# A change to a kernel

A Trainium2 kernel in raw Bass. Each change is traced through the code before it is run; then its result is given, and at the end why.

## The inputs

From the reference program:

~~~python
kernel_name = 'mk_decoder_preln_d1_seqx_r4_ae3bd0'
~~~

The reference program's inputs, by name, type and shape:

~~~text
x: float32 [8, 256, 256]
ctx_1024: float32 [8, 77, 256]
mask_BxSxS2_bk1: bool [8, 256, 77]
L0_attn_W_q: float32 [256, 256]
L0_attn_W_k: float32 [256, 256]
L0_attn_W_v: float32 [256, 256]
L0_attn_W_o: float32 [256, 256]
L0_xattn_W_Q: float32 [256, 1024]
L0_xattn_W_K: float32 [256, 1024]
L0_xattn_W_V: float32 [256, 1024]
L0_xattn_W_O: float32 [1024, 256]
L0_ffn_W_fc: float32 [1024, 256]
L0_ffn_b_fc: float32 [1024]
L0_ffn_A_fc: float32 [16, 256]
L0_ffn_B_fc: float32 [1024, 16]
L0_ffn_W_proj: float32 [256, 1024]
L0_ffn_b_proj: float32 [256]
L0_ffn_A_proj: float32 [16, 1024]
L0_ffn_B_proj: float32 [256, 16]
~~~

## The kernel

This version passes the check below. Parts that the changes do not touch are left out, as marked.

~~~python
from contextlib import ExitStack
import numpy as np
import concourse.bass as bass
from concourse import mybir
P = 128
F32 = mybir.dt.float32
F32R = mybir.dt.float32r
BF16 = mybir.dt.bfloat16
U8 = mybir.dt.uint8
ALU = mybir.AluOpType
ACT = mybir.ActivationFunctionType
AX_X = mybir.AxisListType.X
# ... lines 13 to 18 left out
def decoder_layer(nc, x, ctxT, mask, wqT, wkT, wvT, woT, wQT, wK, wV, wO, wfcT, bfc, Afc, BfcT,
# ... lines 20 to 23 left out
    H = 16
    DH = D // H
    HH = H // 2
# ... lines 27 to 30 left out
    DX = XD // H
# ... lines 32 to 35 left out
    QUAD = 4 * S2
    ROWS2 = H * S2
# ... lines 38 to 43 left out
    with ExitStack() as ctx:
        def sb(name, shape, dt=F32):
            return ctx.enter_context(nc.sbuf_tensor(name, shape, dt))
        def sem(name):
            return ctx.enter_context(nc.semaphore(name))
        bank = ctx.enter_context(nc.psum_tensor("banks", [P, 8, 512], F32))
        def halves(b, w=W):
            return bank[:, b, :].rearrange("p (a n) -> p a n", n=w)
        ident = sb("ident", [P, P])
        ident_bf = sb("ident_bf", [P, P], BF16)
# ... lines 54 to 80 left out
        rc_a = sb("rc_a", [P, QT, H])
        q_stack = sb("q_stack", [P, HH, T], F32R)
        k_stack = sb("k_stack", [P, HH, T], F32R)
        v_aug = sb("v_aug", [P, QT, H, 32])
# ... lines 85 to 139 left out
        trig_ld, const_ld, const_ok = sem("trig_ld"), sem("const_ld"), sem("const_ok")
# ... lines 141 to 160 left out
        s_ps, s_max = sem("s_ps"), sem("s_max")
# ... lines 162 to 222 left out
        def ck_low(b, k, g):
            at = slice(g % 2 * QUAD, (g % 2 + 1) * QUAD)
            if last_element(b):
                return (rot_f[k][:, 0:2 * QUAD] if g > 1 else stacks_f[k][:, ROWS2:ROWS2 + 2 * QUAD])[:, at]
# ... lines 227 to 238 left out
        def _(sp):
# ... lines 240 to 282 left out
            def stacks(n, half):
# ... lines 284 to 292 left out
                for w, (stack, pieces, one) in enumerate(((q_stack, 0, 2 * DH), (k_stack, DH, 0))):
                    rows = rot_dram[w].rearrange("c j (i g p) t -> p (c j i) g t", g=HH, p=2)
                    for p in range(2):
                        at = 64 * p + pieces
                        sp.dma_start(stack[at:at + 2 * DH, part, :].bitcast(F32),
                                     rows[p, :, part]).then_inc(stack_ld[half], 16)
                        at = 64 * p + one
                        sp.dma_start(stack[at:at + DH, part, :].bitcast(F32),
# ... lines 301 to 306 left out
            def shifts(a):
                sp.wait_ge(mT_ok, a + 1)
                sp.sem_inc(waited_sp, 1)
                for p in range(2):
                    sp.dma_start(q_stack[64 * p + SQ:64 * p + SX, :, :].bitcast(F32),
                                 mnegT[p * H:(p + 1) * H, :].bitcast(F32)).then_inc(shift_ld, 16)
# ... lines 313 to 414 left out
        def _(pool):
            pool.memset(ident[:], 0.0)
            pool.memset(causal_qk[:], 0.0).then_inc(const_ok, 1)
            pool.wait_ge(const_ok, 1)
            pool.affine_select(out=ident[:], in_=ident[:], compare_op=ALU.not_equal, fill=1.0, base=0,
                               pattern=[[-1, P]], channel_multiplier=1).then_inc(const_ok, 1)
            pool.affine_select(out=causal_qk[:, 1, :], in_=causal_qk[:, 1, :], compare_op=ALU.is_ge, fill=NEG, base=0,
                               pattern=[[-1, P]], channel_multiplier=1).then_inc(const_ok, 1)
            pool.wait_ge(const_ok, 2)
            pool.tensor_copy(ident_bf[:], ident[:]).then_inc(const_ok, 1)
            pool.memset(x2[:, 1, :], 0.0).then_inc(rows_zero, 1)
            pool.memset(half_a[:], -0.5)
            pool.memset(v_aug[:], 0.0).then_inc(const_ok, 1)
            pool.wait_ge(const_ok, 5)
            pool.memset(v_aug[:, :, :, DH:DH + 1], 1.0).then_inc(const_ok, 1)
            pool.memset(k_stack[:].bitcast(F32), 1.0).then_inc(const_ok, 1)
# ... lines 431 to 610 left out
        def _(pe):
# ... lines 612 to 617 left out
            def keys(m):
# ... lines 619 to 623 left out
                at = 3 + 2 * ((5 * m - 2) % 2) if m else 3
                for half in range(2):
                    for k in range(KD):
                        mm = product(bank[:, at + half, 0:HS], both(wk2, slice(None), k, slice(m * P, m * P + P)),
# ... lines 628 to 630 left out
            def fold(m, k):
# ... lines 632 to 636 left out
                for half in range(2):
                    if k == 0:
                        if m > 0:
                            pe.wait_ge(fold_ok[1], 2 * m - 1 + half)
                        at = 3 + 2 * ((5 * m + 1 + half) % 2)
                    else:
                        if half == 0:
                            pe.wait_ge(fold_ok[0], 2 * m + 2)
                        elif m + 1 < XM:
                            pe.wait_ge(kx_hi, m + 2)
                            pe.wait_ge(kx_lo, m + 2)
                        at = 3 + 2 * ((5 * m + 4 + half) % 2)
                    for first_, last_, i, j in ((True, False, 0, 0), (False, False, 0, 1), (False, True, 1, 0)):
                        for p in range(2):
                            rows = slice(64 * p, 64 * p + DX)
                            mm = pe.matmul(bank[:, at + p, 0:HS], wq2[i][rows, m, k * P:(k + 1) * P],
                                           kT[m % 2][j][rows, half * HS:(half + 1) * HS], start=first_, stop=last_,
                                           skip_group_check=True)
                    mm.then_inc(fold_ps, 1)
            def values2(t):
                if t == 0:
                    pe.wait_ge(w_lo[WV_W], 1)
                    for k in range(KD):
                        pe.wait_ge(fold_ok[k], 2 * XM)
                rows = min(P, NS - t * P)
                for half in range(2):
                    n = 2 * t + half
                    if n >= 4:
                        pe.wait_ge(vx_ok, n - 3)
                    for k in range(KD):
                        mm = product(bank[0:rows, 3 + n % 4, :], both(ctx_s, slice(None), k, slice(t * P, t * P + rows)),
                                     both(wfc, slice(None), k, slice(half * 512, (half + 1) * 512)),
                                     k == 0, k == KD - 1)
                    mm.then_inc(vx_ps, 1)
            def gather_largest(n):
                pe.wait_ge(wmax_ok[n], 1)
                if n == 0:
                    pe.wait_ge(lora_add, 4)
                pe.transpose(bank[0:32, 7, 0:P], wmax[:, n, 0:1].broadcast_to([P, 32]), ident[:]).then_inc(wmax_ps[n], 1)
            def spread_largest(n):
                pe.wait_ge(wmax_ok[n], 2)
                pe.transpose(bank[:, 7, 0:32], wmax[0:32, n, 1:2].broadcast_to([32, P]), ident[0:32, 0:32]).then_inc(wmax_ps[n], 1)
            def lora_down(c):
                if c == 0:
                    pe.wait_ge(wstep[1], 1)
                    pe.wait_ge(lora_ld, 16 * 2)
                    pe.wait_ge(lora_rows_ld, 16 * 5)
                else:
                    pe.wait_ge(lora_add, c)
                for j in range(2):
                    m = 2 * c + j
                    mm = pe.matmul(bank[:, 7, j * D:(j + 1) * D], lora_a[:, m * P:(m + 1) * P], x2[:, 1, :],
                                   start=True, stop=True)
                mm.then_inc(down_ps, 1)
            def transpose_a(a):
                if a == 0:
                    pe.wait_ge(const_ok, 7)
                pe.wait_ge(xn_a_ok, a + 1)
                if a == 1:
                    pe.wait_ge(trig, 2)
                if not (a < 2):
                    pe.wait_ge(att_ok, a - 1)
                for k in range(KD):
                    for q in range(QT):
                        mm = pe.transpose(bank[:, 1, k * T + q * P:k * T + (q + 1) * P],
                                          xn_a[:, q, k * P:(k + 1) * P], ident[:])
                mm.then_inc(xaT_ps, 1)
            def project(a, w):
                if w == 0:
                    pe.wait_ge(xaT_hi, a + 1)
                    pe.wait_ge(xaT_lo, a + 1)
                    if a == 0:
                        pe.wait_ge(w_lo[QKV_W], 1)
                    else:
                        pe.wait_ge(v_ok, a)
                for j in range(2):
                    for k in range(KD):
                        mm = product(halves(2 - w)[:, j, :],
                                     both(wqkv, slice(None), k, slice(w * D + j * P, w * D + (j + 1) * P)),
                                     both(xaT, slice(None), k), k == 0, k == KD - 1)
                mm.then_inc(qk_ps, 1)
            def project_v(a):
                pe.wait_ge(trig, 2 * a + 1)
                for q in range(QT):
                    for k in range(KD):
# ... lines 722 to 727 stand in the diff
                    pe.wait_ge(trig, 2 * rotated)
                    if a > 0:
                        pe.wait_ge(x1_ok, a)
                elif g == 1:
                    pe.wait_ge(v_ok, a + 1)
                    pe.wait_ge(s_max, H * a + 1)
                else:
                    if g == HH // 2:
                        pe.wait_ge(stack_ld[1], 16 * STACK_DMAS * (a + 1))
                    pe.wait_ge(s_max, H * a + 2 * g - 1)
                banks = ((2 * g) % 3, (2 * g + 1) % 3)
                for q in (1, 0):
                    for p in range(2):
                        rows = slice(64 * p, 64 * p + SQ)
                        keys_q = (q + 1) * P
                        mm = pe.matmul(halves(banks[p])[:, 1 - q, 0:keys_q], q_stack[rows, g, q * P:(q + 1) * P],
# ... lines 744 to 749 stand in the diff
                                      mneg_s[:, 1 - q].rearrange("p a c h -> p (a c h)").bitcast(F32), ident[:])
                mm.then_inc(mT_ps, 1)
            def shifted(a, g):
                if g == 0:
                    pe.wait_ge(shift_ld, 16 * 2 * (a + 1))
                ring, bk = shifted_banks(a, g)
                if g >= ring:
                    pe.wait_ge(p_ok, HH * a + g + 1 - ring)
                for k in (1, 0):
                    for p in range(2):
                        rows = slice(64 * p, 64 * p + SX)
                        mm = pe.matmul(halves(bk + p)[:, 1 - k, k * P:T], k_stack[rows, g, k * P:(k + 1) * P],
                                       q_stack[rows, g, k * P:T], start=(k == 1), stop=(k == 0), skip_group_check=True)
                mm.then_inc(st_ps, 1)
            def weigh(a, g):
                pe.wait_ge(causal_ok, HH * a + 2 * g + 2)
                if g == 0:
                    pe.wait_ge(v_ok, a + 1)
                if g == 2:
                    pe.wait_ge(u_ok, 2 * a + 1)
                dst = halves(2)[:, g % 2, :]
                for j in range(4):
                    pe.matmul(dst[32 * j:32 * j + 32, :], v_aug[:, 0, 4 * g + j, :],
                              probs[:, (4 * g + j) % 8, P:3 * P], start=True, stop=False, skip_group_check=True)
                for j in range(4):
                    mm = pe.matmul(dst[32 * j:32 * j + 32, P:T], v_aug[:, 1, 4 * g + j, :],
                                   probs[:, (4 * g + j) % 8, 0:P], start=False, stop=True, skip_group_check=True)
                mm.then_inc(pv_ps, 1)
            def turn_a(a):
                pe.wait_ge(u_ok, 2 * a + 2)
                for q in range(QT):
                    for g in range(4):
                        mm = pe.transpose(bank[:, q, g * P:(g + 1) * P], unnorm[:, g, q * P:(q + 1) * P], ident[:])
                mm.then_inc(ut_ps, 1)
            def turn_back_a(a):
                pe.wait_ge(att_ok, a + 1)
                for k in range(KD):
                    for q in range(QT):
                        mm = pe.transpose(bank[:, 0, k * T + q * P:k * T + (q + 1) * P],
                                          attn[:, q, k * P:(k + 1) * P], ident[:])
                mm.then_inc(atT_ps, 1)
            def output_a(a):
                pe.wait_ge(att_hi, a + 1)
                pe.wait_ge(att_lo, a + 1)
                if a == 0:
                    pe.wait_ge(w_lo[WO_W], 1)
                for q in range(QT):
                    for k in range(KD):
                        mm = product(halves(0)[:, q, :], both(attn_s, slice(None), k, slice(q * P, (q + 1) * P)),
                                     both(wo, slice(None), k), k == 0, k == KD - 1)
                mm.then_inc(o_ps, 1)
            def transpose_b(b, n):
                pe.wait_ge(xn_b_ok, norm_index(b, n) + 1)
                if n == 0 and b == 0:
                    pe.wait_ge(vx_ok, 2 * VT)
                elif n == 0 and not last_element(b):
                    pe.wait_ge(gl_ok, 4 * b - 3)
                elif n == 1 and last_element(b):
                    pe.wait_ge(y_ok, b)
                for k in range(KD):
                    for q in range(QT):
                        mm = pe.transpose(bank[:, turned_bank(b, n), k * T + q * P:k * T + (q + 1) * P],
                                          xn_b[:, q, k * P:(k + 1) * P], ident[:])
                mm.then_inc(xbT_ps, 1)
            def scores2(b, g):
                pe.wait_ge(ck_hi, 4 * b + g + 1)
                pe.wait_ge(ck_lo, 4 * b + g + 1)
                if g == 0:
                    pe.wait_ge(xbT_hi, norm_index(b, 0) + 1)
                    pe.wait_ge(xbT_lo, norm_index(b, 0) + 1)
                    pe.wait_ge(mask_ok, b + 1)
                    if not last_element(b):
                        pe.wait_ge(gl_ok, 4 * b)
                else:
                    pe.wait_ge(sub_ok, 4 * b + g)
                at = scores2_bank(b)
                for q in range(QT):
                    pe.matmul(bank[:, at + q, 0:QUAD], ident_bf[:], mask_bf[:, q].rearrange("p a s -> p (a s)"),
                              start=True, stop=False)
                for q in range(QT):
                    for k in range(KD):
                        mm = product(bank[:, at + q, 0:QUAD], both(normed(b), slice(None), k, slice(q * P, (q + 1) * P)),
                                     (ck_high(b, k, g), ck_low(b, k, g)), False, k == KD - 1)
                mm.then_inc(s2_ps, 1)
            def transpose2(b, g):
# ... lines 835 to 837 left out
                for c in range(2):
                    for p in range(2):
                        for q in range(QT):
                            at = (q * 4 + 2 * c + p) * S2
                            width = min(P, 8 * S2 - at)
                            mm = pe.transpose(bank[0:width, 5 + c, p * T + q * P:p * T + (q + 1) * P],
                                              sc2[g % 2].rearrange("p q a s -> p (q a s)")[:, at:at + width], ident[:])
                mm.then_inc(t2_ps, 1)
            def weigh2(b, g):
# ... lines 847 to 849 left out
                for c in range(2):
                    for j in range(4):
                        col = (2 * g + c) * P + 32 * j
                        mm = pe.matmul(halves(5)[32 * j:32 * j + 32, c, :], v2w[:, col:col + 32],
                                       cross_weights(b)[:, 2 * c + j // 2, :], start=True, stop=True, skip_group_check=True)
                mm.then_inc(c2_ps, 1)
            def output2(b, g):
# ... lines 857 to 864 left out
                for c in range(2):
                    m = 2 * g + c
                    for q in range(QT):
                        mm = product(halves(output2_bank(b))[:, q, :], both(c2, slice(None), c, slice(q * P, (q + 1) * P)),
                                     both(wo2, slice(None), m), m == 0 and q == 0, m == XM - 1,
                                     skip_group_check=True)
                mm.then_inc(o2_ps, 1)
            def narrow(b):
# ... lines 873 to 876 left out
                for k in range(KD):
                    for piece in range(2):
                        mm = pe.matmul(bank[:, 7, 0:T], up_a[:, k, :], normed(b)[piece][:, k, :],
                                       start=(k == 0 and piece == 0), stop=(k == KD - 1 and piece == 1))
                mm.then_inc(up_ps, 1)
            def hidden(b, g):
# ... lines 883 to 890 left out
                for c in range(2):
                    m = 2 * g + c
                    for k in range(KD):
                        for piece in range(2):
                            pe.matmul(halves(hidden_bank(b, g))[:, c, :], wfc[0][:, k, m * P:(m + 1) * P], normed(b)[piece][:, k, :],
                                      start=(c == 0 and k == 0 and piece == 0), stop=False, skip_group_check=True)
# ... lines 897 to 900 left out
                for c in range(2):
                    m = 2 * g + c
                    mm = pe.matmul(halves(hidden_bank(b, g))[:, c, :], up_b[:, m * P:(m + 1) * P], up_x[:], start=False, stop=True,
                                   skip_group_check=True)
                mm.then_inc(fc_ps, 1)
            def project_down(b, g):
# ... lines 907 to 909 left out
                for c in range(2):
                    m = 2 * g + c
                    for q in range(QT):
                        mm = product(halves(7)[:, q, :], both(hid, slice(None), m, slice(q * P, (q + 1) * P)),
                                     both(wpj, slice(None), m), m == 0 and q == 0, m == FM - 1,
                                     skip_group_check=True)
# ... lines 916 to 1207 left out
        def _(act):
# ... lines 1209 to 1215 left out
            def keys(m):
# ... lines 1217 to 1219 left out
                at = 3 + 2 * ((5 * m - 2) % 2) if m else 3
                copy(kT[m % 2][0].rearrange("p (h n) -> p h n", h=2), bank[:, at:at + 2, 0:HS], kx_hi)
            def fold(m, half):
# ... lines 1223 to 1226 left out
                at = 3 + 2 * ((5 * m + 1 + half) % 2)
                copy(folded(i, half), bank[:, at:at + 2, 0:HS].rearrange("p a (b s) -> p b a s", s=S2), fold_ok[0])
            def values2(t):
# ... lines 1230 to 1232 left out
                for half in range(2):
                    n = 2 * t + half
                    act.wait_ge(vx_ps, n + 1)
                    act.activation(v_stage[t][0:rows, half * 512:(half + 1) * 512], bank[0:rows, 3 + n % 4, :],
# ... lines 1237 to 1239 left out
            def xaT_part(a):
                act.wait_ge(xaT_ps, a + 1)
                act.wait_ge(v_ps, a)
                copy(xaT[0][:].rearrange("p k t -> p (k t)"), bank[:, 1, :], xaT_hi)
            def values(a):
                act.wait_ge(v_ps, a + 1)
                act.wait_ge(pv_ps, 4 * a)
                copy(v_aug[:, :, :, 0:DH], halves(2).rearrange("p q (h d) -> p q h d", h=H), v_ok)
# ... lines 1248 to 1252 left out
            def maxima(a):
                act.wait_ge(mT_ps, a + 1)
                act.wait_ge(shift_ld, 32 * a)
                copy(mnegT[:], bank[0:32, 0, 0:T], mT_ok)
            def exponentials(a, g, rotated):
# ... lines 1258 to 1266 left out
                act.activation(probs[:, n:n + 2, :], bank[:, bk:bk + 2, P:4 * P], ACT.Exp,
# ... lines 1268 to 1273 left out
            def attention_hi(a):
                act.wait_ge(atT_ps, a + 1)
                copy(attn_s[0].rearrange("p k t -> p (k t)"), bank[:, 0, :], att_hi)
            def xbT_part(b, n):
# ... lines 1278 to 1282 left out
                copy(normed(b)[0][:].rearrange("p k t -> p (k t)"), bank[:, turned_bank(b, n), :], xbT_hi)
# ... lines 1284 to 1294 left out
            def probabilities2(b, g):
# ... lines 1296 to 1302 left out
                copy(cross_weights(b).rearrange("p (c a) t -> p c (a t)", c=2), bank[:, 5:7, :], p2T_ok)
# ... lines 1304 to 1307 left out
            def narrow(b):
                act.wait_ge(up_ps, b + 1)
                act.wait_ge(fc_ps, 4 * b)
                copy(up_x[:], bank[:, 7, 0:T], up_hi)
# ... lines 1312 to 1545 left out
        def _(dve):
# ... lines 1547 to 1554 left out
            def largest_of_all(n):
                dve.wait_ge(wmax_ps[n], 1)
                dve.tensor_reduce(wmax[0:32, n, 1:2], bank[0:32, 7, 0:P], AX_X, ALU.max).then_inc(wmax_ok[n], 1)
            def scale(n, k):
                dve.wait_ge(wmax_ps[n], 2)
                dve.tensor_scalar(wscale[:, n:n + 1], bank[:, 7, 0:1], 1.0 / QMAX, None, ALU.mult).then_inc(wstep[n], 1)
# ... lines 1561 to 1589 left out
            def narrow_lo(b):
                dve.wait_ge(up_hi, b + 1)
                low(up_x[32:64, :], bank[32:64, 7, 0:T], up_x[32:64, :], up_lo)
            def add_lora(n, k, c):
# ... lines 1594 to 1596 left out
                dve.scalar_tensor_tensor(out=w, in0=bank[:, 7, :], scalar=LORA_SCALE, in1=w,
# ... lines 1598 to 1603 left out
            def keys(m):
                dve.wait_ge(kx_hi, m + 1)
                at = 3 + 2 * ((5 * m - 2) % 2) if m else 3
                low(kT[m % 2][1].rearrange("p (h n) -> p h n", h=2), bank[:, at:at + 2, 0:HS],
                    kT[m % 2][0].rearrange("p (h n) -> p h n", h=2), kx_lo)
            def fold(m, half):
# ... lines 1610 to 1613 left out
                at = 3 + 2 * ((5 * m + 4 + half) % 2)
                dve.tensor_copy(folded(i, half), bank[:, at:at + 2, 0:HS].rearrange("p a (b s) -> p b a s", s=S2)) \
# ... lines 1616 to 1645 left out
            def xaT_part(a):
                dve.wait_ge(xaT_hi, a + 1)
                low(xaT[1][:].rearrange("p k t -> p (k t)"), bank[:, 1, :],
# ... lines 1649 to 1664 left out
            def maxima(a, h):
                if h == 0:
                    dve.wait_ge(m_split, 2 * a)
                    if a == 0:
                        dve.wait_ge(const_ok, 3)
# ... lines 1670 to 1672 left out
                for q in (1, 0):
                    keys_q = (q + 1) * P
                    scores_q = bank[:, h % 3, (1 - q) * 2 * P:(1 - q) * 2 * P + keys_q]
# ... lines 1676 to 1679 left out
                last.then_inc(s_max, 1)
            def split_max(a):
                dve.wait_ge(s_max, H * a + H)
# ... lines 1683 to 1686 left out
            def attention(a):
                dve.wait_ge(ut_ps, a + 1)
                u = bank[:, 0:QT, :].rearrange("p q (h e) -> p q h e", h=H)
                dve.reciprocal(rc_a[:], u[:, :, :, DH]).then_inc(rca_ok, 1)
                dve.wait_ge(rca_ok, a + 1)
                for q in range(QT):
                    last = dve.tensor_tensor(attn[:, q, :].rearrange("p (h d) -> p h d", h=H), u[:, q, :, 0:DH],
                                             rc_a[:, q].rearrange("p h -> p h ()").broadcast_to([P, H, DH]), ALU.mult)
                last.then_inc(att_ok, 1)
            def attention_lo(a):
                dve.wait_ge(att_hi, a + 1)
                low(attn_s[1].rearrange("p k t -> p (k t)"), bank[:, 0, :],
# ... lines 1699 to 1718 left out
            def xbT_part(b, n):
                dve.wait_ge(xbT_hi, norm_index(b, n) + 1)
                low(normed(b)[1][:].rearrange("p k t -> p (k t)"), bank[:, turned_bank(b, n), :],
                    normed(b)[0][:].rearrange("p k t -> p (k t)"), xbT_lo)
            def softmax2(b, g):
                r = g % 2
                at = scores2_bank(b)
                dve.wait_ge(s2_ps, 4 * b + g + 1)
                ps = bank[:, at:at + QT, 0:QUAD].rearrange("p q (a s) -> p q a s", s=S2)
# ... lines 1728 to 2044 left out
def kernel(x, ctx_1024, mask_BxSxS2_bk1, L0_attn_W_q, L0_attn_W_k, L0_attn_W_v, L0_attn_W_o, L0_xattn_W_Q,
# ... lines 2046 to 2049 left out
    H = 16
    nb, tokens, d = x.shape
    hw = d // H
    def rotary_order(w):
        w = np.asarray(w).reshape(H // 2, 2, hw // 2, 2, d)
        return w.transpose(4, 3, 2, 0, 1).reshape(d, d)
    cos, sin = rotary_tables(tokens, hw, H)
# ... lines 2057 to 2078 left out
~~~

## The check

Each version is built for the chip and then run in the instruction-level simulator with its race detector on. The run must end, and the outputs must be finite and agree with the reference within bounds. A version can fail by a data race, a semaphore race, a deadlock, NaN or inf, wrong values, a read of memory that it has not written, or a refusal by the build. The simulator fills memory that was never written with NaN and refuses most reads of bytes that still belong to an earlier tile.

## Change 1, to the kernel above

~~~diff
--- before.py
+++ after.py
@@ -722,6 +722,11 @@
                         mm = product(halves(2)[:, q, :], both(xaT, slice(None), k, slice(q * P, (q + 1) * P)),
                                      both(wqkv, slice(None), k, slice(2 * D, 3 * D)), k == 0, k == KD - 1)
                 mm.then_inc(v_ps, 1)
+            def keep_busy(at, n):
+                pe.wait_ge(const_ok, 7)
+                for i in range(n):
+                    pe.matmul(bank[:, at, i % 4 * P:(i % 4 + 1) * P], ident_bf[:], ident_bf[:], start=True, stop=True,
+                              skip_group_check=True)
             def scores(a, g, rotated):
                 if g == 0:
                     pe.wait_ge(stack_ld[0], 16 * STACK_DMAS * (a + 1))
@@ -744,6 +749,8 @@
                                        k_stack[rows, g, 0:keys_q], start=(q == 1), stop=(q == 0), skip_group_check=True)
                 mm.then_inc(s_ps, 1)
             def transpose_max(a):
+                pe.wait_ge(s_max, H * a + H - 2)
+                keep_busy((H - 3) % 3, 12)
                 pe.wait_ge(m_split, 2 * a + 2)
                 for q in range(QT):
                     mm = pe.transpose(bank[0:32, 0, q * P:(q + 1) * P],
~~~

### Trace

1. The diff, hunk by hunk.
- Hunk 1 adds `keep_busy(at, n)` on TensorE: `pe.wait_ge(const_ok, 7)`, then n matmuls of `ident_bf` by `ident_bf` into `bank[:, at, i % 4 * P:(i % 4 + 1) * P]` with `start=True, stop=True`, and no increment.
- Hunk 2 adds to `transpose_max(a)`: `pe.wait_ge(s_max, H * a + H - 2)` and `keep_busy((H - 3) % 3, 12)`, ahead of the `m_split` wait.

2. Numbers. H = 16, so the bank is 13 % 3 = 1. The wait is `s_max >= 16a + 14`: 14 for a = 0, 30 for a = 1. Trips i = 0..3 write columns 0:128, 128:256, 256:384, 384:512; i = 5 writes 128:256; i = 11 writes 384:512. The whole of bank 1 is written three times, in bounds.

3. Operands. Both are bf16 [128, 128] in SBUF; the output is fp32, 128 columns, inside one bank. That is a legal matmul. Is `ident_bf` written? `pool.tensor_copy(ident_bf[:], ident[:]).then_inc(const_ok, 1)` is the fourth increment. The increments on Pool number 7: `causal_qk` memset, two `affine_select`, the copy, two `v_aug` memsets, `k_stack` memset. A wait for 7 needs all of them, so the copy is covered.

4. Which heads use bank 1? In `scores`, `banks = ((2 * g) % 3, (2 * g + 1) % 3)`, so head h lands in bank h % 3, and DVE reads `bank[:, h % 3, ...]`. Bank 1 holds heads 1, 4, 7, 10, 13. g = 6 writes heads 12, 13 to banks 0, 1; g = 7 writes heads 14, 15 to banks 2, 0.

5. Has DVE finished head 13 when the dummy writes begin? `last.then_inc(s_max, 1)` fires once per head, and `split_max` waits for `H * a + H`, so 16 per element. Head h done gives 16a + h + 1; head 13 gives 16a + 14, exactly the new wait. Check against the existing constant: g = 7 waits `H * a + 2 * g - 1` = 16a + 13, heads 0..12 done, freeing bank 0 (head 12) and bank 2 (head 11). The counting agrees. The increment rides on the last DVE instruction of the head, as with every existing reuse wait; the bodies at lines 1676 to 1679 are left out.

6. Concurrent access. While the dummies write bank 1, DVE reads head 14 in bank 2 and head 15 in bank 0. The Trainium skill, PSUM — Partial Sum Buffer, says collisions arise per bank and quadrant, and different banks run clean. Bank 1 is disjoint from both.

7. Earlier users of bank 1. `transpose_a` and `project(a, 1)` (`halves(2 - w)`) write it; their readers are released before `scores` writes head 1 there, through `xaT_hi`, `xaT_lo` and `trig` waits already on the PE queue. The dummies come after those scores matmuls. Do the cross-attention or MLP stages put live data in bank 1 between head 13 and `transpose_max`? `turned_bank`, `scores2_bank`, `hidden_bank`, `output2_bank` and the PE call order are left out. The printed fixed banks of those stages are 3 to 7.

8. Later users. The dummies carry no increment; does a later reader race with them? `shifted`, `turn_a` and `transpose_a(a + 1)` are PE writes issued later, and readers wait on their increments (`ut_ps`, `xaT_ps`). The Trainium skill, TensorE: Matmul & The Clock Gate, states that matmuls start and end in program order, so `mm.then_inc(mT_ps, 1)` on the following transposes already fires after the dummies end. The next neighbour, the transpose, writes bank 0 after `m_split`, a different bank, so no row-tile clash.

9. Written bits. `start=True` clears the bits of bank 1 on all quadrants, then sets them on its columns. The scores group for head 13 ended with `stop=(q == 0)`. `shifted` opens with `start=(k == 1)`, which clears the bank again, and its k = 0 matmul then overwrites columns 256:512. Leftover identity values sit only in columns a later group does not write; the `Exp` reads `P:4 * P`, which k = 1 (columns 128:256) and k = 0 (256:512) fill completely for T = 256.

10. Semaphores. `s_max >= 16a + 14` is implied by the later `m_split >= 2a + 2`, since `split_max` waits for 16a + 16; no new cycle forms. In the printed lines only `maxima` increments `s_max`, and element a + 1 cannot add to it before PE issues its scores. `const_ok` 7 is the same value `transpose_a` waits on.

11. Weighing. No fault was found. The riskiest new access is the write over bank 1 against DVE's read of head 13, closed by `pe.wait_ge(s_max, H * a + H - 2)`. The residual risk is an unprinted bank choice placing live data in bank 1. The dummy results are not consumed, so the version is expected to pass.

Verdict before the run: it passes the check (chance of passing: 85 in 100).

### Result

The version passed the check. It also gave the right result on a Trainium2 chip.

## Why change 1 passed

A near version failed with a data race:

~~~text
PsumBankConflict: PSUM bank conflict (core 0): DVE READ(banks) and the earlier PE WRITE(banks) both use PSUM bank 0, partitions 0-31, and nothing orders them: the earlier instruction is PE instruction #640 and engine DVE is only synchronized with PE instructions through #628.
Prior Instruction I-2031 :  PE Matmult out=[dt.float32@banks_set+384:[[4096, 128], [1, 128]]] in=[dt.bfloat16@ident_bf_set:[[128, 128], [1, 128]], dt.bfloat16@ident_bf_set:[[128, 128], [1, 128]]] start_tensor_calc=False stop_tensor_calc=False tile_size=(128, 128) tile_position=(0, 0) 
[cut]
~~~

From that version to this one:

~~~diff
--- before.py
+++ after.py
@@ -725,6 +725,6 @@
             def keep_busy(at, n):
                 pe.wait_ge(const_ok, 7)
-                for _ in range(n):
-                    pe.matmul(bank[:, at, 3 * P:4 * P], ident_bf[:], ident_bf[:], start=False, stop=False,
+                for i in range(n):
+                    pe.matmul(bank[:, at, i % 4 * P:(i % 4 + 1) * P], ident_bf[:], ident_bf[:], start=True, stop=True,
                               skip_group_check=True)
             def scores(a, g, rotated):
@@ -750,5 +750,6 @@
                 mm.then_inc(s_ps, 1)
             def transpose_max(a):
-                keep_busy((H - 1) % 3, 12)
+                pe.wait_ge(s_max, H * a + H - 2)
+                keep_busy((H - 3) % 3, 12)
                 pe.wait_ge(m_split, 2 * a + 2)
                 for q in range(QT):
~~~

The exposed place is the bank that the filler matmuls write while DVE still reads scores from PSUM. DVE reads head h from `bank[:, h % 3, ...]`. With H = 16, `(H - 3) % 3` is bank 1, whose last head is 13. At one `s_max` increment per head, `pe.wait_ge(s_max, H * a + H - 2)` (16a + 14) holds TensorE until head 13 is read; heads 14 and 15 lie in banks 2 and 0.

The near version called `keep_busy((H - 1) % 3, 12)`, bank 0, without that wait. Its message names a filler matmul (I-2031, `ident_bf` by `ident_bf`, offset 384 = `3 * P`) and an unordered DVE read in bank 0, likely `maxima` for head 15. That head reads columns 0:256 and 256:384, so the columns were likely disjoint. The rule, from the message and from the Trainium skill, PSUM — Partial Sum Buffer: two engines are kept apart by bank and quadrant, not by address, and disjoint columns still collide on trn2.

Both versions write bank 0 in the following transposes; `pe.wait_ge(m_split, 2 * a + 2)` protects those, behind `split_max`'s wait for `H * a + H`. Bank 1 without the wait: not run. The near version on a chip: not run.

The trace in hindsight. The forecast was right. Step 5 decided it: head 13 done gives 16a + 14, the new wait; step 6 placed the remaining reads in banks 2 and 0. One claim of step 8 is unsupported: it lists `transpose_a(a + 1)` as issued after the filler matmuls, while the PE call order is left out. The waits in `transpose_a` (`pe.wait_ge(trig, 2)` for `a == 1`, `pe.wait_ge(att_ok, a - 1)` later) suggest that it is issued ahead of the scores of element a, which would make it an earlier user of bank 1. Step 5 rested on the left-out body of `maxima`; step 7 on the unprinted bank helpers and PE call order; step 9 on T = 256 and W, inferred rather than printed; step 10 on the left-out `m_split` increments. The pass, with the right result on the chip, settles for these inputs the doubt of steps 7 and 11 about live data in bank 1.

To carry over. When filler matmuls are added that write a PSUM bank from a rotation another engine reads, work out the last item held in that bank and check that TensorE waits for that item's read count. Unused columns of a bank still being read are no safe target, since the guard goes by bank and quadrant.
